# A change to a kernel

A Trainium2 kernel in Tile for eight cores. Each change is traced through the code before it is run; then its result is given, and at the end why.

## The inputs

From the reference program:

~~~python
kernel_name = 'mk_flamingo_gated_d1_seqx_r4_635fb9'
~~~

The reference program's inputs, by name, type and shape, before any split over the cores:

~~~text
x: bfloat16 [32, 128, 512]
ctx_512: bfloat16 [32, 128, 128]
g_xattn: bfloat16 [1]
g_ffn: bfloat16 [1]
L0_xattn_Wq: bfloat16 [2048, 512]
L0_xattn_w_kc_q: bfloat16 [16, 128, 384]
L0_xattn_w_kc_kv: bfloat16 [16, 128, 128]
L0_xattn_W_qr: bfloat16 [16, 384, 64]
L0_xattn_W_kr: bfloat16 [16, 128, 64]
L0_xattn_Wo: bfloat16 [512, 2048]
L0_ffn_router: bfloat16 [512, 8]
L0_ffn_w_up_gate: bfloat16 [8, 512, 704]
L0_ffn_w_down: bfloat16 [8, 352, 512]
L0_ffn_shared_w_up_gate: bfloat16 [512, 2816]
L0_ffn_shared_w_down: bfloat16 [1408, 512]
~~~

## The kernel

This version passes the check below.

~~~python
import numpy as np
import ml_dtypes
import concourse.bass as bass
from concourse import mybir
from concourse.kernels.custom_comms.mesh import tile_mesh_allgather_device
from concourse.libnrt import PhysicalAddress, get_dma_mask_from_physical, logical_to_physical_core_id
F32 = mybir.dt.float32
F16 = mybir.dt.float16
BF16 = mybir.dt.bfloat16
I32 = mybir.dt.int32
U32 = mybir.dt.uint32
ACT = mybir.ActivationFunctionType
ALU = mybir.AluOpType
AX = mybir.AxisListType
GROUPS = [list(range(8))]
NSTAT = 8
NOVF = 7
NBLK = NSTAT + NOVF
CAP = 1280.0
EPS = 1e-5
def input_shard_spec():
    all8 = ("core_a", "core_b", "hbm")
    return {
        "x": (all8, None, None),
        "ctx_512": (all8, None, None),
        "L0_xattn_Wq": (all8, None),
        "L0_xattn_w_kc_q": (all8, None, None),
        "L0_xattn_W_qr": (all8, None, None),
        "L0_xattn_w_kc_kv": (all8, None, None),
        "L0_xattn_Wo": (None, all8),
    }
def _tables():
    inv = 1.0 / 10000.0 ** (np.arange(0, 128, 2, dtype=np.float32) / 128)
    fr = np.arange(128, dtype=np.float32)[:, None] * inv[None]
    sin = np.repeat(np.sin(fr), 2, -1).astype(np.float32)
    cos = np.repeat(np.cos(fr), 2, -1).astype(np.float32)
    sinr = np.concatenate([-sin[:, :64], sin[:, 64:]], -1)
    ident = np.eye(128, dtype=np.float32)
    upper = (np.arange(128)[:, None] < np.arange(128)[None]).astype(np.float32)
    iota8 = np.tile(np.arange(8, dtype=np.float32)[None], (128, 1))
    iota16 = np.tile(np.arange(16, dtype=np.float32)[None], (128, 1))
    stat = np.tile(128.0 * np.arange(8, dtype=np.float32)[None], (128, 1))
    f32 = np.concatenate([cos, sinr, iota8, iota16, stat], 1).astype(np.float32)
    ones = np.ones((128, 128), np.float32)
    f16 = np.concatenate([ident, upper, ones], 1).astype(np.float16)
    mask = np.zeros((8, 16, 8, 8), np.float32)
    for r in range(8):
        mask[r, :, :r, :] = 1.0
    return f32, f16, ident.astype(ml_dtypes.bfloat16), mask.reshape(8, -1)
def _root_route(arm):
    rank = arm.logical % 8
    root = logical_to_physical_core_id(arm.logical - rank, arm.node_id_4, trn_type="TRN2")
    pa = PhysicalAddress.from_phys(root, node_id=arm.node_id_4)
    legal = get_dma_mask_from_physical(arm.pa.phys, root)
    picked = [e for e in range(16) if legal >> e & 1][:8]
    assert len(picked) == 8
    return rank, {"pid": pa.pnc, "routing_id": pa.rid, "dma_engine_mask": sum(1 << e for e in picked)}
def kernel(tc, ins, outs):
    nc = tc.nc
    out = outs[0]
    f32np, f16np, idbf_np, mask_np = _tables()
    c32_d = nc.inline_tensor(f32np, name="c32tab")
    c16_d = nc.inline_tensor(f16np, name="c16tab")
    idb_d = nc.inline_tensor(idbf_np, name="idbtab")
    msk_d = nc.inline_tensor(mask_np, name="msktab")
    def act_copy(o, i):
        return nc.scalar.activation(o, i, ACT.Copy)
    def dve_copy(o, i):
        return nc.vector.tensor_copy(o, i)
    def after(later, earlier):
        tc.add_manual_dep(later.ins, earlier.ins.name, mybir.DependencyInfo(mybir.DependencyClass.Sync, mybir.DependencyReason.DATA), reason="bulk load behind the exchanges")
    with (
        tc.tile_pool(name="per", bufs=1) as per,
        tc.tile_pool(name="wst", bufs=5) as wst,
        tc.tile_pool(name="dr", bufs=1, space=bass.MemoryType.DRAM) as dr,
        tc.psum_pool(name="ps", bufs=1) as psp,
    ):
        nbuf = {"sc": 4, "cx": 2, "tp": 1, "po": 1}
        def ps(shape, dt=F32, tag="sc"):
            return psp.tile(shape, dt, name=f"ps_{tag}", tag=tag, bufs=nbuf[tag])
        pre_cm = tc.tile_pool(name="att", bufs=1)
        att = pre_cm.__enter__()
        at2_cm = tc.tile_pool(name="at2", bufs=2)
        at2 = at2_cm.__enter__()
        pre_cm2 = tc.tile_pool(name="pre", bufs=1)
        pre = pre_cm2.__enter__()
        wkq = pre.tile([128, 2, 384], BF16, name="wkq")
        nc.sync.dma_start(out=wkq[:], in_=ins["L0_xattn_w_kc_q"].rearrange("h k q -> k h q"))
        idb = per.tile([128, 128], BF16, name="idb")
        nc.scalar.dma_start(out=idb[:], in_=idb_d[:, :])
        wqr = pre.tile([128, 2, 3, 64], BF16, name="wqr")
        nc.sync.dma_start(out=wqr[:], in_=ins["L0_xattn_W_qr"].rearrange("h (j q) r -> q h j r", q=128))
        wq = pre.tile([128, 2, 512], BF16, name="wq")
        nc.scalar.dma_start(out=wq[:], in_=ins["L0_xattn_Wq"].rearrange("(h k) d -> k h d", k=128))
        c32 = per.tile([128, 288], F32, name="c32")
        nc.scalar.dma_start(out=c32[:], in_=c32_d[:, :])
        cx = pre.tile([128, 4, 128], BF16, name="cx")
        nc.sync.dma_start(out=cx[:], in_=ins["ctx_512"].rearrange("t p d -> p t d"))
        c16 = per.tile([128, 384], F16, name="c16")
        nc.scalar.dma_start(out=c16[:], in_=c16_d[:, :])
        id16 = c16[:, 0:128]
        upper = c16[:, 128:256]
        ones = c16[:, 256:384]
        cosT = c32[:, 0:128]
        sinT = c32[:, 128:256]
        iota8 = c32[:, 256:264]
        iota16 = c32[:, 264:280]
        stat8 = c32[:, 280:288]
        xb = per.tile([128, 4, 512], BF16, name="xb")
        for t in range(0, 4, 2):
            nc.sync.dma_start(out=xb[:, t:t + 2], in_=ins["x"][t:t + 2].rearrange("t p d -> p t d"))
        wkr = pre.tile([128, 16, 64], BF16, name="wkr")
        nc.scalar.dma_start(out=wkr[:], in_=ins["L0_xattn_W_kr"].rearrange("h d r -> d h r"))
        gsc = per.tile([128, 2], BF16, name="gsc")
        nc.scalar.dma_start(out=gsc[:, 0:1], in_=ins["g_xattn"][:].partition_broadcast(128))
        nc.scalar.dma_start(out=gsc[:, 1:2], in_=ins["g_ffn"][:].partition_broadcast(128))
        wo = pre.tile([128, 4, 256], BF16, name="wo")
        wkv = pre.tile([128, 2, 128], BF16, name="wkv")
        rtr = per.tile([128, 4, 8], BF16, name="rtr")
        msk = per.tile([16, 64], F32, name="msk")
        pid = nc.sync.partition_id()
        mh = per.tile([128, 4], F32, name="mh")
        nc.gpsimd.memset(mh[:], -0.5)
        zt = per.tile([128, 512], F16, name="zt")
        nc.gpsimd.memset(zt[:], 0.0)
        one8 = per.tile([128, 8], F32, name="one8")
        nc.gpsimd.memset(one8[:], 1.0)
        xg = dr.tile([NBLK * 128, 512], F16, name="xg")
        og = dr.tile([NBLK * 128, 512], F16, name="og")
        x1 = per.tile([128, 4, 512], F32, name="x1")
        xn2 = per.tile([128, 4, 512], F16, name="xn2")
        xn2T = per.tile([128, 4, 512], F16, name="xn2T")
        wsu = per.tile([128, 4, 2816], BF16, name="wsu")
        wsd = per.tile([128, 11, 512], BF16, name="wsd")
        th = per.tile([128, 2], F32, name="th")
        def ln_stats(src, st, t):
            nc.vector.bn_stats(st[:, t, 0:6], src)
            nc.vector.bn_aggr(st[:, t, 6:8], st[:, t, 0:6])
        def rstd_of(st, t0, t1):
            nc.vector.tensor_scalar_add(st[:, t0:t1, 8:9], st[:, t0:t1, 7:8], EPS)
            nc.gpsimd.tensor_tensor(st[:, t0:t1, 9:10], st[:, t0:t1, 8:9], mh[:, t0:t1].unsqueeze(2), ALU.pow)
        order_cm = tc.manual_schedule(engines={mybir.EngineType.PE, mybir.EngineType.Activation, mybir.EngineType.DVE, mybir.EngineType.Pool})
        order_cm.__enter__()
        warm = per.tile([128, 8], F32, name="warm")
        nc.scalar.activation(warm[:], one8[:], ACT.Exp)
        kvr = att.tile([128, 4, 128], F16, name="kvr")
        ta = pre.tile([128, 4, 128], F32, name="ta")
        tb = pre.tile([128, 4, 128], F32, name="tb")
        nc.gpsimd.tensor_tensor(ta[:], cx[:], cosT.unsqueeze(1).to_broadcast([128, 4, 128]), ALU.mult)
        wkT = pre.tile([128, 6, 128], BF16, name="wkT")
        pt = ps([128, 6, 128], BF16)
        for h in range(2):
            for j in range(3):
                nc.tensor.transpose(pt[:, h * 3 + j, :], wkq[:, h, j * 128:(j + 1) * 128], idb[:])
        dve_copy(wkT[:], pt[:])
        pp = ps([128, 2, 64])
        for h in range(2):
            for j in range(3):
                nc.tensor.matmul(pp[:, h, :], wkT[:, h * 3 + j, :], wqr[:, h, j, :], start=(j == 0), stop=(j == 2))
        ph = pre.tile([128, 2, 64], F16, name="ph")
        dve_copy(ph[:], pp[:])
        pw = ps([128, 4, 2, 64])
        for c in range(4):
            for h in range(2):
                nc.tensor.matmul(pw[:, c, h, :], wq[:, h, c * 128:(c + 1) * 128], ph[:, h, :], start=True, stop=True)
        wf_m = pre.tile([128, 512], F16, name="wf_m")
        act_copy(wf_m[:], pw[:].rearrange("p c h r -> p (c h r)"))
        wf = pre.tile([128, 8, 512], F16, name="wf")
        tile_mesh_allgather_device(tc, wf[:], wf_m[:], "R p f -> S p R f", replica_groups=GROUPS)
        st1 = pre.tile([128, 4, 10], F32, name="st1")
        xn = pre.tile([128, 4, 512], F16, name="xn")
        xnT = pre.tile([128, 4, 512], F16, name="xnT")
        nc.vector.tensor_tensor(tb[:, :, 0:64], cx[:, :, 64:128], sinT[:, 0:64].unsqueeze(1).to_broadcast([128, 4, 64]), ALU.mult)
        nc.vector.tensor_tensor(tb[:, :, 64:128], cx[:, :, 0:64], sinT[:, 64:128].unsqueeze(1).to_broadcast([128, 4, 64]), ALU.mult)
        ln_stats(xb[:, 0, :], st1, 0)
        nc.vector.tensor_tensor(kvr[:], ta[:], tb[:], ALU.add)
        ln_stats(xb[:, 1, :], st1, 1)
        rstd_of(st1, 0, 2)
        kvT = pre.tile([128, 512], F16, name="kvT")
        pt = ps([128, 512], F16, "tp")
        for b in range(4):
            nc.tensor.transpose(pt[:, b * 128:(b + 1) * 128], kvr[:, b, :], id16)
        gate = dve_copy(kvT[:], pt[:])
        after(nc.sync.dma_start(out=wo[:], in_=ins["L0_xattn_Wo"].rearrange("(c p) k -> p c k", p=128)), gate)
        after(nc.sync.dma_start(out=wkv[:], in_=ins["L0_xattn_w_kc_kv"].rearrange("h k d -> k h d")), gate)
        krT = att.tile([128, 8, 512], F16, name="krT")
        qrT = att.tile([128, 8, 512], F16, name="qrT")
        ln_stats(xb[:, 2, :], st1, 2)
        ln_stats(xb[:, 3, :], st1, 3)
        rstd_of(st1, 2, 4)
        nc.scalar.activation(th[:], gsc[:], ACT.Tanh)
        for p in range(8):
            pk = ps([128, 512], F32, "cx" if p % 3 == 2 else "sc")
            nc.tensor.matmul(pk[:], wkr[:, 2 * p:2 * p + 2, :].rearrange("d h r -> d (h r)"), kvT[:], start=True, stop=True)
            act_copy(krT[:, p, :], pk[:])
        for t in range(4):
            nc.vector.tensor_scalar(xn[:, t, :], xb[:, t, :], st1[:, t, 6:7], st1[:, t, 9:10], ALU.subtract, ALU.mult)
        for cc in range(2):
            pt = ps([128, 2, 512], F16)
            for c2 in range(2):
                c = cc * 2 + c2
                for t in range(4):
                    nc.tensor.transpose(pt[:, c2, t * 128:(t + 1) * 128], xn[:, t, c * 128:(c + 1) * 128], id16)
            (dve_copy if cc == 0 else act_copy)(xnT[:, cc * 2:cc * 2 + 2, :], pt[:])
        woT = pre.tile([128, 2, 512], BF16, name="woT")
        pt = ps([128, 2, 512], BF16)
        for h in range(2):
            for c in range(4):
                nc.tensor.transpose(pt[:, h, c * 128:(c + 1) * 128], wo[:, c, h * 128:(h + 1) * 128], idb[:])
        act_copy(woT[:], pt[:])
        g_m = pre.tile([128, 1024], F16, name="g_m")
        gw = att.tile([128, 8, 1024], F16, name="gw")
        def fold_out():
            for h in range(2):
                pg = ps([128, 512])
                nc.tensor.matmul(pg[:], wkv[:, h, :], woT[:, h, :], start=True, stop=True)
                nc.scalar.activation(g_m[:, h * 512:(h + 1) * 512], pg[:], ACT.Copy, scale=th[:, 0:1])
            tile_mesh_allgather_device(tc, gw[:], g_m[:], "R p f -> S p R f", replica_groups=GROUPS, stream="g")
        def q_rope(p, copy):
            pq = ps([128, 512], F32, "cx")
            for c in range(4):
                nc.tensor.matmul(pq[:], wf[:, p, c * 128:(c + 1) * 128], xnT[:, c, :], start=(c == 0), stop=(c == 3))
            return copy(qrT[:, p, :], pq[:])
        st2 = per.tile([128, 4, 10], F32, name="st2")
        G = [dict() for _ in range(8)]
        B = [dict() for _ in range(4)]
        def scores(i):
            b, q4 = divmod(i, 2)
            sl = slice(b * 128, (b + 1) * 128)
            g = G[i]
            g["ex"] = at2.tile([128, 8, 128], F16, name="ex", bufs=3)
            for n in ("nmx", "sm", "rc"):
                g[n] = at2.tile([128, 8], F32, name=n, bufs=3)
            g["sc"] = [ps([128, 4, 128]), ps([128, 4, 128])]
            for p4 in range(4):
                p = q4 * 4 + p4
                for h2 in range(2):
                    nc.tensor.matmul(g["sc"][h2][:, p4, :], qrT[64 * h2:64 * h2 + 64, p, sl], krT[64 * h2:64 * h2 + 64, p, sl], start=True, stop=True)
        def maxes(i):
            g = G[i]
            for h2 in range(2):
                nc.vector.tensor_reduce(g["nmx"][:, h2 * 4:h2 * 4 + 4], g["sc"][h2][:], AX.X, ALU.max, negate=True)
        def exps(i, h2):
            g = G[i]
            for p4 in range(4):
                s = h2 * 4 + p4
                nc.scalar.activation(g["ex"][:, s, :], g["sc"][h2][:, p4, :], ACT.Exp, bias=g["nmx"][:, s:s + 1], accum_out=g["sm"][:, s:s + 1])
        def normalise(i, h2):
            g = G[i]
            if h2 == 0:
                g["an"] = at2.tile([128, 8, 128], F16, name="an")
            s4 = slice(h2 * 4, h2 * 4 + 4)
            nc.vector.reciprocal(g["rc"][:, s4], g["sm"][:, s4])
            nc.gpsimd.tensor_tensor(g["an"][:, s4, :], g["ex"][:, s4, :], g["rc"][:, s4].unsqueeze(2).to_broadcast([128, 4, 128]), ALU.mult)
        def transposes(i):
            g = G[i]
            pt = ps([128, 8, 128], F16, "tp")
            for s in range(8):
                nc.tensor.transpose(pt[:, s, :], g["an"][:, s, :], id16)
            g["aT"] = at2.tile([128, 8, 128], F16, name="aT")
            dve_copy(g["aT"][:], pt[:])
        def context(i):
            b, q4 = divmod(i, 2)
            g = G[i]
            if q4 == 0:
                B[b]["ct"] = at2.tile([128, 8, 2, 128], F16, name="ct")
            g["pc"] = []
            for hf in range(2):
                pc = ps([128, 4, 128], F32, "cx")
                nc.tensor.matmul(pc[:].rearrange("p a s -> p (a s)"), kvr[:, b, :], g["aT"][:, hf * 4:hf * 4 + 4, :].rearrange("p a s -> p (a s)"), start=True, stop=True)
                g["pc"].append(pc)
        def context_out(i):
            b, q4 = divmod(i, 2)
            for hf in range(2):
                (act_copy if hf or q4 else dve_copy)(B[b]["ct"][:, q4 * 4:q4 * 4 + 4, hf, :], G[i]["pc"][hf][:])
        def outproj(i):
            b, q4 = divmod(i, 2)
            if q4 == 0:
                B[b]["po"] = ps([128, 512], F32, "po")
            for n in range(8):
                p, hf = q4 * 4 + n % 4, n // 4
                nc.tensor.matmul(B[b]["po"][:], B[b]["ct"][:, p, hf, :], gw[:, p, hf * 512:hf * 512 + 512], start=(q4 == 0 and n == 0), stop=(q4 == 1 and n == 7))
        def residual(b):
            nc.vector.tensor_tensor(x1[:, b, :], B[b]["po"][:], xb[:, b, :], ALU.add)
        def ln2(b):
            ln_stats(x1[:, b, :], st2, b)
            rstd_of(st2, b, b + 1)
        def ln_apply(b):
            nc.vector.tensor_scalar(xn2[:, b, :], x1[:, b, :], st2[:, b, 6:7], st2[:, b, 9:10], ALU.subtract, ALU.mult)
        def ln_transpose(b):
            sl = slice(b * 128, (b + 1) * 128)
            pt = ps([128, 4, 128], F16, "tp")
            for c in range(4):
                nc.tensor.transpose(pt[:, c, :], xn2[:, b, c * 128:(c + 1) * 128], id16)
            (dve_copy if b == 3 else act_copy)(xn2T[:, :, sl], pt[:])
        mx = per.tile([128, 4, 8], F32, name="mx")
        mi = per.tile([128, 4, 8], U32, name="mi")
        oh = per.tile([128, 4, 2, 8], F32, name="oh")
        oc = per.tile([128, 9, 8], F16, name="oc")
        nc.gpsimd.memset(oc[:, 0, :], 0.0)
        def logits(t):
            pl = ps([128, 8], F32, "tp")
            for c in range(4):
                nc.tensor.matmul(pl[:], xn2T[:, c, t * 128:(t + 1) * 128], rtr[:, c, :], start=(c == 0), stop=(c == 3))
            nc.vector.max(mx[:, t, :], pl[:])
            nc.vector.max_index(mi[:, t, :], mx[:, t, :], pl[:])
            nc.vector.tensor_tensor(oh[:, t], iota8.unsqueeze(1).to_broadcast([128, 2, 8]), mi[:, t, 0:2].unsqueeze(2).to_broadcast([128, 2, 8]), ALU.is_equal)
            nc.vector.tensor_tensor(oc[:, 5 + t, :], oh[:, t, 0], oh[:, t, 1], ALU.add)
            nc.vector.tensor_tensor(oc[:, t + 1, :], oc[:, t, :], oc[:, 5 + t, :], ALU.add)
        S = [dict() for _ in range(11)]
        def shared_mm(j, s0, s1):
            for kind in (0, 1):
                if s0 == 0:
                    S[j][kind] = ps([128, 512], F32, "cx" if j == 2 else "sc")
                z = S[j][kind]
                o = 1408 * kind + j * 128
                for c in range(4):
                    nc.tensor.matmul(z[:, s0:s1], wsu[:, c, o:o + 128], xn2T[:, c, s0:s1], start=(c == 0), stop=(c == 3))
        W = [None] * NBLK
        late = {}
        def load_block_weights(b, e, eng):
            pool = late["pool"] if b % 8 >= 5 else wst
            wb = pool.tile([128, 4 * 704 + 3 * 512], BF16, name="wb")
            W[b] = wb
            return [
                eng.dma_start(out=wb[:, 0:2816].rearrange("p (c m) -> p c m", c=4), in_=ins["L0_ffn_w_up_gate"][e, :, :].rearrange("o (c p) m -> p (o c) m", p=128)),
                eng.dma_start(out=wb[:, 2816:3840].rearrange("p (c m) -> p c m", c=2), in_=ins["L0_ffn_w_down"][e, 0:256, :].rearrange("o (c p) m -> p (o c) m", p=128)),
                eng.dma_start(out=wb[0:96, 3840:4352], in_=ins["L0_ffn_w_down"][e, 256:352, :].rearrange("o p m -> (o p) m")),
            ]
        for p in range(4):
            gate = q_rope(p, dve_copy)
            if p == 0:
                fold_out()
        bulk = [
            nc.sync.dma_start(out=wsu[:], in_=ins["L0_ffn_shared_w_up_gate"].rearrange("(c p) m -> p c m", p=128)),
            nc.sync.dma_start(out=xg[:, :].rearrange("(b p) f -> p b f", p=128), in_=zt[:].unsqueeze(1).to_broadcast([128, NBLK, 512])),
            nc.sync.dma_start(out=rtr[:], in_=ins["L0_ffn_router"].rearrange("(c p) e -> p c e", p=128)),
            nc.sync.dma_start(out=msk[:], in_=msk_d[bass.ds(pid, 1), :].rearrange("o (p f) -> (o p) f", p=16)),
        ]
        for b in range(5):
            bulk += load_block_weights(b, slice(b, b + 1), nc.sync)
        bulk.append(nc.sync.dma_start(out=wsd[:], in_=ins["L0_ffn_shared_w_down"].rearrange("(j p) n -> p j n", p=128)))
        for load in bulk:
            after(load, gate)
        scores(0)
        maxes(0)
        for p in range(4, 8):
            q_rope(p, dve_copy if p > 4 else act_copy)
        for g in range(10):
            if g >= 4 and g % 2 == 0:
                residual((g - 4) // 2)
            if 1 <= g <= 8:
                transposes(g - 1)
            if g + 1 < 8:
                scores(g + 1)
            if g < 8:
                exps(g, 0)
                normalise(g, 0)
            if 1 <= g <= 8:
                context(g - 1)
            if g + 1 < 8:
                maxes(g + 1)
            if g < 8:
                exps(g, 1)
                normalise(g, 1)
            if 1 <= g <= 8:
                context_out(g - 1)
            if g >= 6 and g % 2 == 0:
                logits((g - 6) // 2)
            if g >= 8:
                shared_mm(g - 8, 0, 256)
            if g >= 5 and g % 2 == 1:
                ln_apply((g - 5) // 2)
            if g >= 2:
                outproj(g - 2)
            if g >= 5 and g % 2 == 1:
                ln_transpose((g - 5) // 2)
            if g >= 4 and g % 2 == 0:
                ln2((g - 4) // 2)
        residual(3)
        ln2(3)
        ln_apply(3)
        for j in range(2):
            shared_mm(j, 256, 384)
        logits(2)
        shared_mm(2, 0, 384)
        ln_transpose(3)
        for j in range(3):
            shared_mm(j, 384, 512)
        pre_cm2.__exit__(None, None, None)
        order_cm.__exit__(None, None, None)
        at2_cm.__exit__(None, None, None)
        pre_cm.__exit__(None, None, None)
        with tc.tile_pool(name="moe", bufs=1) as moe, tc.tile_pool(name="blk", bufs=3) as blk, tc.tile_pool(name="wst2", bufs=3) as wst2:
            late["pool"] = wst2
            for b in range(5, 8):
                load_block_weights(b, slice(b, b + 1), nc.sync)
            hsT = moe.tile([128, 11, 512], F16, name="hsT")
            def shared_act(j, spare_dve=False):
                sg = blk.tile([128, 512], F16, name="sg")
                nc.scalar.activation(sg[:], S[j][0][:], ACT.Silu)
                if spare_dve:
                    su = blk.tile([128, 512], F16, name="su")
                    act_copy(su[:], S[j][1][:])
                    nc.gpsimd.tensor_tensor(hsT[:, j, :], su[:], sg[:], ALU.mult)
                else:
                    nc.vector.tensor_tensor(hsT[:, j, :], S[j][1][:], sg[:], ALU.mult)
            logits(3)
            for j in range(3):
                shared_act(j, True)
            pr = ps([128, 5, 8], F32, "po")
            nc.tensor.matmul(pr[:, 4, :], ones, oc[:, 4, :], start=True, stop=True)
            nc.tensor.matmul(pr[:, 0:4, :].rearrange("p a e -> p (a e)"), ones, oc[:, 0:4, :].rearrange("p a e -> p (a e)"), start=True, stop=False)
            nc.tensor.matmul(pr[:, 0:4, :].rearrange("p a e -> p (a e)"), upper, oc[:, 5:9, :].rearrange("p a e -> p (a e)"), start=False, stop=True)
            shared_mm(3, 0, 512)
            rk = moe.tile([128, 5, 8], F32, name="rk")
            dve_copy(rk[:], pr[:])
            cnt = rk[:, 4, :]
            nb = moe.tile([128, 4, 8], F32, name="nb")
            nc.vector.tensor_scalar(nb[:, 0, :], cnt, 128.0, None, ALU.is_gt)
            for j in range(2, 4):
                nc.vector.scalar_tensor_tensor(nb[:, 0, :], cnt, 128.0 * j, nb[:, 0, :], ALU.is_gt, ALU.add)
            nc.vector.tensor_tensor_scan(nb[:, 1, :], one8[:], nb[:, 0, :], 0.0, ALU.mult, ALU.add)
            nc.vector.tensor_tensor(nb[:, 2, :], nb[:, 1, :], nb[:, 0, :], ALU.subtract)
            nc.vector.tensor_scalar(nb[:, 2, :], nb[:, 2, :], 128.0, 896.0, ALU.mult, ALU.add)
            nc.vector.tensor_tensor(nb[:, 3, :], nb[:, 2, :], stat8, ALU.subtract)
            sl4 = moe.tile([128, 4, 8], F32, name="sl4")
            nc.vector.scalar_tensor_tensor(sl4[:], rk[:, 0:4, :], 127.5, nb[:, 3, :].unsqueeze(1).to_broadcast([128, 4, 8]), ALU.is_ge, ALU.mult)
            nc.vector.tensor_tensor(sl4[:], sl4[:], rk[:, 0:4, :], ALU.add)
            nc.vector.tensor_tensor(sl4[:], sl4[:], stat8.unsqueeze(1).to_broadcast([128, 4, 8]), ALU.add)
            tmp = moe.tile([128, 4, 2, 8], F32, name="tmp")
            nc.vector.tensor_tensor(tmp[:], oh[:], sl4[:].unsqueeze(2).to_broadcast([128, 4, 2, 8]), ALU.mult)
            slf = moe.tile([128, 8], F32, name="slf")
            nc.vector.tensor_reduce(slf[:], tmp[:].rearrange("p t k e -> p (t k) e"), AX.X, ALU.add)
            sli = moe.tile([128, 8], I32, name="sli")
            dve_copy(sli[:], slf[:])
            scat = []
            for t in range(4):
                for k in range(2):
                    i = nc.gpsimd.indirect_dma_start(
                        out=xg[:, :], out_offset=bass.IndirectOffsetOnAxis(ap=sli[:, t * 2 + k:t * 2 + k + 1], axis=0),
                        in_=xn2[:, t, :], in_offset=None)
                    for j in scat:
                        tc.declare_no_dep(i.ins, j.ins, reason="rows of distinct slots")
                    scat.append(i)
            be = moe.tile([128, 8, 8], F32, name="be")
            nc.vector.tensor_tensor(be[:], iota16[:, 0:8].unsqueeze(2).to_broadcast([128, 8, 8]), nb[:, 1, :].unsqueeze(1).to_broadcast([128, 8, 8]), ALU.is_ge)
            bef = moe.tile([128, 8], F32, name="bef")
            nc.vector.tensor_reduce(bef[:], be[:], AX.X, ALU.add)
            bei = moe.tile([128, 8], I32, name="bei")
            nc.vector.tensor_scalar(bei[:], bef[:], 7.0, None, ALU.min)
            shared_act(3, True)
            cm = moe.tile([16, 8], F32, name="cm")
            dve_copy(cm[:], rk[0:16, 4, :])
            call = moe.tile([16, 8, 8], F32, name="call")
            tile_mesh_allgather_device(tc, call[:], cm[:], "R p f -> S p R f", replica_groups=GROUPS)
            for j in range(4, 9):
                shared_mm(j, 0, 512)
                shared_act(j)
            XB, XT, HT = {}, [None] * NBLK, [None] * NBLK
            def load_xg(q):
                n = min(2, NBLK - 2 * q)
                XB[q] = blk.tile([128, 2, 512], F16, name="xgb", bufs=4)
                nc.sync.dma_start(out=XB[q][:, 0:n, :], in_=xg[q * 256:q * 256 + n * 128, :].rearrange("(b p) f -> p b f", p=128))
            def stage_a(b):
                pt = ps([128, 4, 128], F16, "tp")
                for c in range(4):
                    nc.tensor.transpose(pt[:, c, :], XB[b // 2][:, b % 2, c * 128:(c + 1) * 128], id16)
                XT[b] = blk.tile([128, 4, 128], F16, name="xgT")
                dve_copy(XT[b][:], pt[:])
            def stage_b(b):
                wb = W[b]
                pgt = ps([128, 3, 128])
                pup = ps([128, 3, 128])
                for half, pz in ((0, pgt), (1, pup)):
                    for j in range(3):
                        for c in range(4):
                            o = c * 704 + half * 352 + j * 128
                            nc.tensor.matmul(pz[:, j, :], wb[:, o:o + 128], XT[b][:, c, :], start=(c == 0), stop=(c == 3))
                sgb = blk.tile([128, 3, 128], F16, name="sgb")
                nc.scalar.activation(sgb[:], pgt[:], ACT.Silu)
                HT[b] = blk.tile([128, 3, 128], F16, name="hT")
                nc.vector.tensor_tensor(HT[b][:], pup[:], sgb[:], ALU.mult)
            def stage_c(b):
                wb = W[b]
                pd = ps([128, 512], F32, "cx")
                for j in range(3):
                    k = 128 if j < 2 else 96
                    nc.tensor.matmul(pd[:], HT[b][0:k, j, :], wb[0:k, 2816 + j * 512:2816 + (j + 1) * 512], start=(j == 0), stop=(j == 2))
                ob = blk.tile([128, 512], F16, name="ob")
                act_copy(ob[:], pd[:])
                nc.scalar.dma_start(out=og[b * 128:(b + 1) * 128, :], in_=ob[:])
            for q in range(4):
                load_xg(q)
            stage_a(0)
            stage_a(1)
            for b in range(NBLK):
                if b % 2 == 0 and b // 2 + 4 < 8:
                    load_xg(b // 2 + 4)
                if b + 8 < NBLK:
                    j = b
                    e = nc.sync.value_load(bei[0:1, j:j + 1], min_val=0, max_val=7)
                    load_block_weights(b + 8, bass.ds(e, 1), nc.sync)
                stage_b(b)
                if b + 2 < NBLK:
                    stage_a(b + 2)
                if b >= 1:
                    stage_c(b - 1)
            stage_c(NBLK - 1)
            for j in range(9, 11):
                shared_mm(j, 0, 512)
                shared_act(j)
            cmk = moe.tile([16, 8, 8], F32, name="cmk")
            nc.vector.tensor_tensor(cmk[:], call[:], msk[:].rearrange("p (r e) -> p r e", r=8), ALU.mult)
            cps = moe.tile([16, 8], F32, name="cps")
            nc.vector.tensor_reduce(cps[:], cmk[:].rearrange("p r e -> p e r"), AX.X, ALU.add)
            e0 = moe.tile([16, 128], F32, name="e0")
            nc.vector.memset(e0[:], 0.0625)
            pv = ps([128, 8], F32, "po")
            nc.tensor.matmul(pv[:], e0[:], cps[:], start=True, stop=True)
            gp = moe.tile([128, 4, 8], F32, name="gp")
            nc.vector.tensor_tensor(gp[:], rk[:, 0:4, :], pv[:].unsqueeze(1).to_broadcast([128, 4, 8]), ALU.add)
            nc.vector.tensor_scalar(gp[:], gp[:], CAP - 0.5, None, ALU.is_lt)
            nc.vector.tensor_tensor(tmp[:], oh[:], gp[:].unsqueeze(2).to_broadcast([128, 4, 2, 8]), ALU.mult)
            vld = moe.tile([128, 4, 2], F32, name="vld")
            nc.vector.tensor_reduce(vld[:].rearrange("p t k -> p (t k)"), tmp[:].rearrange("p t k e -> p (t k) e"), AX.X, ALU.add)
            dl = moe.tile([128, 4], F32, name="dl")
            nc.vector.tensor_tensor(dl[:], mx[:, :, 0], mx[:, :, 1], ALU.subtract)
            tz = moe.tile([128, 4], F32, name="tz")
            nc.scalar.activation(tz[:], dl[:], ACT.Tanh, scale=0.5)
            wt = moe.tile([128, 4, 2], F32, name="wt")
            nc.vector.tensor_scalar(wt[:, :, 0], tz[:], 0.5, 0.5, ALU.mult, ALU.add)
            nc.vector.tensor_scalar(wt[:, :, 1], tz[:], -0.5, 0.5, ALU.mult, ALU.add)
            nc.vector.tensor_tensor(wt[:], wt[:], vld[:], ALU.mult)
            nc.vector.tensor_scalar(wt[:], wt[:], th[:, 1:2], None, ALU.mult)
            ok = {}
            for t in range(4):
                for k in range(2):
                    ok[t, k] = moe.tile([128, 512], F16, name=f"ok{t}{k}")
                    nc.gpsimd.indirect_dma_start(
                        out=ok[t, k][:], out_offset=None, in_=og[:, :],
                        in_offset=bass.IndirectOffsetOnAxis(ap=sli[:, t * 2 + k:t * 2 + k + 1], axis=0))
            fin = moe.tile([128, 4, 512], BF16, name="fin")
            every = moe.tile([128, 4, 8, 512], BF16, name="every")
            with tc.collective(replica_groups=GROUPS, shared_outs=[every[:]], sems=4) as cc:
                pd = []
                for t in range(4):
                    pd.append(ps([128, 512]))
                    for j in range(11):
                        nc.tensor.matmul(pd[t][:], hsT[:, j, t * 128:(t + 1) * 128], wsd[:, j, :], start=(j == 0), stop=(j == 10))
                for t in range(4):
                    acc = x1[:, t, :]
                    steps = [(pd[t][:], th[:, 1:2]), (ok[t, 0][:], wt[:, t, 0:1]), (ok[t, 1][:], wt[:, t, 1:2])]
                    if t >= 2:
                        steps = steps[1:] + steps[:1]
                    for i, (v, w) in enumerate(steps):
                        nc.vector.scalar_tensor_tensor(acc if i < 2 else fin[:, t, :], v, w, acc, ALU.mult, ALU.add)
                    for arm in tc.SwitchCoreId([mybir.EngineType.Pool, mybir.EngineType.SP]):
                        rank, route = _root_route(arm)
                        cc.remote_dma(every[:, t, rank, :], fin[:, t, :], remote_sem=cc.sems[t], **route)
                        if rank == 0:
                            cc.wait_inc(cc.sems[t], 64, acquire=[every[:, t]])
                            nc.sync.dma_start(out=out.rearrange("(r t) p f -> p r t f", t=4)[:, :, t, :], in_=every[:, t])
~~~

## The check

Each version is built for the chip and then run in the instruction-level simulator with its race detector on. The run must end, and the outputs must be finite and agree with the reference within bounds. A version can fail by a data race, a semaphore race, a deadlock, NaN or inf, wrong values, a read of memory that it has not written, or a refusal by the build. The simulator fills memory that was never written with NaN and refuses most reads of bytes that still belong to an earlier tile. Tile gives a tile its slot at its first write; tiles of one tag take their slots in the order in which the code first writes them, while other ready work may be reordered; a deadlock over slots is found when the kernel is built.

## Change 1, to the kernel above

~~~diff
--- before.py
+++ after.py
@@ -40,7 +40,7 @@
     iota8 = np.tile(np.arange(8, dtype=np.float32)[None], (128, 1))
     iota16 = np.tile(np.arange(16, dtype=np.float32)[None], (128, 1))
     stat = np.tile(128.0 * np.arange(8, dtype=np.float32)[None], (128, 1))
-    f32 = np.concatenate([cos, sinr, iota8, iota16, stat], 1).astype(np.float32)
+    f32 = np.concatenate([cos, sinr, iota8, iota16, stat, 896.0 - stat], 1).astype(np.float32)
     ones = np.ones((128, 128), np.float32)
     f16 = np.concatenate([ident, upper, ones], 1).astype(np.float16)
     mask = np.zeros((8, 16, 8, 8), np.float32)
@@ -92,7 +92,7 @@
         nc.sync.dma_start(out=wqr[:], in_=ins["L0_xattn_W_qr"].rearrange("h (j q) r -> q h j r", q=128))
         wq = pre.tile([128, 2, 512], BF16, name="wq")
         nc.scalar.dma_start(out=wq[:], in_=ins["L0_xattn_Wq"].rearrange("(h k) d -> k h d", k=128))
-        c32 = per.tile([128, 288], F32, name="c32")
+        c32 = per.tile([128, 296], F32, name="c32")
         nc.scalar.dma_start(out=c32[:], in_=c32_d[:, :])
         cx = pre.tile([128, 4, 128], BF16, name="cx")
         nc.sync.dma_start(out=cx[:], in_=ins["ctx_512"].rearrange("t p d -> p t d"))
@@ -106,6 +106,7 @@
         iota8 = c32[:, 256:264]
         iota16 = c32[:, 264:280]
         stat8 = c32[:, 280:288]
+        ovf8 = c32[:, 288:296]
         xb = per.tile([128, 4, 512], BF16, name="xb")
         for t in range(0, 4, 2):
             nc.sync.dma_start(out=xb[:, t:t + 2], in_=ins["x"][t:t + 2].rearrange("t p d -> p t d"))
@@ -273,11 +274,11 @@
             b, q4 = divmod(i, 2)
             for hf in range(2):
                 (act_copy if hf or q4 else dve_copy)(B[b]["ct"][:, q4 * 4:q4 * 4 + 4, hf, :], G[i]["pc"][hf][:])
-        def outproj(i):
+        def outproj(i, n0, n1):
             b, q4 = divmod(i, 2)
-            if q4 == 0:
+            if q4 == 0 and n0 == 0:
                 B[b]["po"] = ps([128, 512], F32, "po")
-            for n in range(8):
+            for n in range(n0, n1):
                 p, hf = q4 * 4 + n % 4, n // 4
                 nc.tensor.matmul(B[b]["po"][:], B[b]["ct"][:, p, hf, :], gw[:, p, hf * 512:hf * 512 + 512], start=(q4 == 0 and n == 0), stop=(q4 == 1 and n == 7))
         def residual(b):
@@ -288,11 +289,11 @@
         def ln_apply(b):
             nc.vector.tensor_scalar(xn2[:, b, :], x1[:, b, :], st2[:, b, 6:7], st2[:, b, 9:10], ALU.subtract, ALU.mult)
         def ln_transpose(b):
-            sl = slice(b * 128, (b + 1) * 128)
-            pt = ps([128, 4, 128], F16, "tp")
+            B[b]["lt"] = ps([128, 4, 128], F16, "tp" if b == 3 else "cx")
             for c in range(4):
-                nc.tensor.transpose(pt[:, c, :], xn2[:, b, c * 128:(c + 1) * 128], id16)
-            (dve_copy if b == 3 else act_copy)(xn2T[:, :, sl], pt[:])
+                nc.tensor.transpose(B[b]["lt"][:, c, :], xn2[:, b, c * 128:(c + 1) * 128], id16)
+        def ln_transpose_out(b):
+            dve_copy(xn2T[:, :, b * 128:(b + 1) * 128], B[b]["lt"][:])
         mx = per.tile([128, 4, 8], F32, name="mx")
         mi = per.tile([128, 4, 8], U32, name="mi")
         oh = per.tile([128, 4, 2, 8], F32, name="oh")
@@ -346,46 +347,59 @@
         maxes(0)
         for p in range(4, 8):
             q_rope(p, dve_copy if p > 4 else act_copy)
-        for g in range(10):
-            if g >= 4 and g % 2 == 0:
+        for g in range(9):
+            even = g % 2 == 0
+            if g >= 4 and even:
                 residual((g - 4) // 2)
-            if 1 <= g <= 8:
+            if g >= 1:
                 transposes(g - 1)
             if g + 1 < 8:
                 scores(g + 1)
             if g < 8:
                 exps(g, 0)
                 normalise(g, 0)
-            if 1 <= g <= 8:
+            if g >= 2:
+                outproj(g - 2, 0, 3)
+            if g >= 1:
                 context(g - 1)
             if g + 1 < 8:
                 maxes(g + 1)
+            if g >= 6 and even:
+                ln_transpose_out((g - 6) // 2)
             if g < 8:
                 exps(g, 1)
                 normalise(g, 1)
-            if 1 <= g <= 8:
+            if g >= 1:
                 context_out(g - 1)
-            if g >= 6 and g % 2 == 0:
+            if g >= 6 and even:
                 logits((g - 6) // 2)
-            if g >= 8:
-                shared_mm(g - 8, 0, 256)
-            if g >= 5 and g % 2 == 1:
+            if g == 8:
+                shared_mm(0, 0, 256)
+            if g >= 5 and not even:
                 ln_apply((g - 5) // 2)
             if g >= 2:
-                outproj(g - 2)
-            if g >= 5 and g % 2 == 1:
+                outproj(g - 2, 3, 8)
+            if g >= 5 and not even:
                 ln_transpose((g - 5) // 2)
-            if g >= 4 and g % 2 == 0:
+            if g >= 4 and even:
                 ln2((g - 4) // 2)
+        ln_apply(2)
+        outproj(7, 0, 8)
         residual(3)
+        ln_transpose(2)
+        ln_transpose_out(2)
         ln2(3)
-        ln_apply(3)
+        shared_mm(1, 0, 256)
         for j in range(2):
             shared_mm(j, 256, 384)
         logits(2)
+        ln_apply(3)
         shared_mm(2, 0, 384)
         ln_transpose(3)
-        for j in range(3):
+        ln_transpose_out(3)
+        shared_mm(0, 384, 512)
+        logits(3)
+        for j in range(1, 3):
             shared_mm(j, 384, 512)
         pre_cm2.__exit__(None, None, None)
         order_cm.__exit__(None, None, None)
@@ -405,7 +419,6 @@
                     nc.gpsimd.tensor_tensor(hsT[:, j, :], su[:], sg[:], ALU.mult)
                 else:
                     nc.vector.tensor_tensor(hsT[:, j, :], S[j][1][:], sg[:], ALU.mult)
-            logits(3)
             for j in range(3):
                 shared_act(j, True)
             pr = ps([128, 5, 8], F32, "po")
@@ -417,23 +430,22 @@
             dve_copy(rk[:], pr[:])
             cnt = rk[:, 4, :]
             nb = moe.tile([128, 4, 8], F32, name="nb")
+            rks = moe.tile([128, 4, 8], F32, name="rks")
+            sl4 = moe.tile([128, 4, 8], F32, name="sl4")
+            tmp = moe.tile([128, 4, 2, 8], F32, name="tmp")
+            sli = moe.tile([128, 8], I32, name="sli")
             nc.vector.tensor_scalar(nb[:, 0, :], cnt, 128.0, None, ALU.is_gt)
+            nc.vector.tensor_tensor(rks[:], rk[:, 0:4, :], stat8.unsqueeze(1).to_broadcast([128, 4, 8]), ALU.add)
             for j in range(2, 4):
                 nc.vector.scalar_tensor_tensor(nb[:, 0, :], cnt, 128.0 * j, nb[:, 0, :], ALU.is_gt, ALU.add)
             nc.vector.tensor_tensor_scan(nb[:, 1, :], one8[:], nb[:, 0, :], 0.0, ALU.mult, ALU.add)
             nc.vector.tensor_tensor(nb[:, 2, :], nb[:, 1, :], nb[:, 0, :], ALU.subtract)
-            nc.vector.tensor_scalar(nb[:, 2, :], nb[:, 2, :], 128.0, 896.0, ALU.mult, ALU.add)
-            nc.vector.tensor_tensor(nb[:, 3, :], nb[:, 2, :], stat8, ALU.subtract)
-            sl4 = moe.tile([128, 4, 8], F32, name="sl4")
+            nc.vector.scalar_tensor_tensor(nb[:, 3, :], nb[:, 2, :], 128.0, ovf8, ALU.mult, ALU.add)
             nc.vector.scalar_tensor_tensor(sl4[:], rk[:, 0:4, :], 127.5, nb[:, 3, :].unsqueeze(1).to_broadcast([128, 4, 8]), ALU.is_ge, ALU.mult)
-            nc.vector.tensor_tensor(sl4[:], sl4[:], rk[:, 0:4, :], ALU.add)
-            nc.vector.tensor_tensor(sl4[:], sl4[:], stat8.unsqueeze(1).to_broadcast([128, 4, 8]), ALU.add)
-            tmp = moe.tile([128, 4, 2, 8], F32, name="tmp")
+            nc.vector.tensor_tensor(sl4[:], sl4[:], rks[:], ALU.add)
             nc.vector.tensor_tensor(tmp[:], oh[:], sl4[:].unsqueeze(2).to_broadcast([128, 4, 2, 8]), ALU.mult)
-            slf = moe.tile([128, 8], F32, name="slf")
-            nc.vector.tensor_reduce(slf[:], tmp[:].rearrange("p t k e -> p (t k) e"), AX.X, ALU.add)
-            sli = moe.tile([128, 8], I32, name="sli")
-            dve_copy(sli[:], slf[:])
+            with nc.allow_low_precision("whole slot numbers below 1920"):
+                nc.vector.tensor_reduce(sli[:], tmp[:].rearrange("p t k e -> p (t k) e"), AX.X, ALU.add)
             scat = []
             for t in range(4):
                 for k in range(2):
~~~

### Trace

1. The hunks, in order.
 - `_tables`: eight columns `896.0 - stat` join `f32`; `c32` grows from 288 to 296 columns, and `ovf8 = c32[:, 288:296]`.
 - `outproj(i, n0, n1)`: the eight matmuls into tag `po` can be split.
 - `ln_transpose` splits. Tag becomes `cx` for b<3 and stays `tp` for b=3; `ln_transpose_out` copies on VectorE into `xn2T`.
 - Main loop: 9 trips instead of 10, with outproj split 0..3 and 3..8 around `context`.
 - Tail: `ln_apply(2)`, `outproj(7,0,8)`, `ln_transpose(2)`, `shared_mm(1,0,256)` and `logits(3)` move or are added.
 - Routing: `rks` is new, `slf` goes, `nb[:, 2]` is no longer rescaled, and the reduce writes int32 `sli` directly.

2. Table width. The pieces are cos 128, sinr 128, iota8 8, iota16 16, stat 8 and the new 8, which make 296. The tile is `[128, 296]` and the DMA copies `c32_d[:, :]` whole, so `ovf8` is written by the same load as `stat8`. SBUF grows by 32 bytes here and by 128 for `rks`, less 32 for `slf`, which is small.

3. Does the split outproj keep its accumulation? `po` is allocated when `q4 == 0 and n0 == 0`. At g=2, i=0: n=0..2 go first with start on n=0, then `context(1)` writes `cx` banks, then n=3..7 add. At g=3, i=1 has q4=1, so the old tile is reused and stop falls on n=7. At g=8, i=6 opens po for b=3; `outproj(7, 0, 8)` ends it after the loop. By the Trainium skill's PSUM page `first_mm` clears one bank in the written quadrants; the matmuls in between target other banks. The `ct` halves read at n=0..2 were written by `context_out(g-2)` in trip g-1.

4. Is `po` free when reopened earlier in the trip? At g=4, i=2 needs b=0's tile released by `residual(0)`, which stands at the top of g=4 and needs `outproj(1)` from g=3. At g=8 `residual(2)` needs `outproj(5)` from g=7. PE waits only on VectorE work already issued, so this is free of a cycle.

5. Tag `cx` has two slots; can the longer-lived `lt` deadlock it? At g=5 `context(4)` takes A and B, and `context_out(4)` frees both; `ln_transpose(0)` takes one, say A. At g=6 `context(5)` writes hf=0 into B, and hf=1 needs A, whose last reader `ln_transpose_out(0)` stands later in the code, after `maxes(7)`. PE stalls there.
 What VectorE has before that copy: `residual(1)` (outproj(3), done in g=5), the `aT` copy of `transposes(5)` (earlier on PE), the reciprocal of `normalise(6,0)` (ACT exps on scores(6) from g=5), and `maxes(7)` (scores(7), issued on PE before `context(5)`). ACT's earlier item is `context_out(4)`, already fed.

6. The buffers those instructions need must be free as well. `ex`, `nmx`, `sm`, `rc` have 3 buffers; index 7 needs index 4's released, which `normalise(4)` finished in g=4. `aT(5)` needs `aT(3)`, freed by `context(3)`. `sc` for scores(7) needs sc(5), freed by `exps(5)` on ACT. None needs `context(5)` hf=1. So VectorE reaches the copy, A is freed and PE resumes; the order differs from code order across engines only, while each engine's own order holds. At g=8 the same holds with `lt(1)` and `context(7)`, and no scores or exps precede it.

7. Are `xn2T` columns ready for each reader? At g=6 `ln_transpose_out(0)` precedes `logits(0)`. At g=8 `ln_transpose_out(1)` precedes `logits(1)` and `shared_mm(0,0,256)`. In the tail `ln_transpose_out(2)` precedes every read of 256:384, and `ln_transpose_out(3)` precedes the reads of 384:512 and `logits(3)`. `shared_mm(1,0,256)` reads columns written in g=6 and g=8.

8. LN chain: `ln2(2)` closes g=8, `ln_apply(2)` follows it. `ln2(3)` follows `residual(3)`, and `ln_apply(3)` precedes `ln_transpose(3)`. The oc chain runs logits 0, 1, 2, 3, so each `oc[:, t]` exists before its sum.

9. Slots in the tail. `shared_mm(0)` and `shared_mm(1)` take all four `sc`; sc(6) and sc(7) were freed by exps. `ln_transpose(2)` takes a `cx` slot freed by `context_out(7)`, and its copy stands before `shared_mm(2,0,384)`, which takes both. On `tp`: pl(2) is freed by `max_index`, lt(3) by its copy, then pl(3). VectorE order matches PE order throughout: logits(2), ln_apply(3), the copy, logits(3). Within each shared bank one column group ends before the next starts, so clearing has-written bits leaves finished sums intact.

10. Do the j=0..2 shared groups cover 0:512? j=0 and j=1 get 0:256, 256:384, 384:512; j=2 gets 0:384 and 384:512. Each tile is allocated when s0 == 0, once.

11. Routing arithmetic. Before: nb3 = 128·excl + 896 − stat. Now `scalar_tensor_tensor` gives excl·128 + (896 − stat), the same. `sl4` = flag·nb3 + (rk + stat), with `rks` written before use. Example: e=3, rank 130, excl 1 gives 640 + 130 + 384 = 1154 = 896 + 128 + 130, as before. `nb[:, 2]` has no other reader; `be` reads `nb[:, 1]`.

12. Is the int32 reduce legal and exact? The Trainium skill's VectorE page states fp32 internal compute, exact below 2^24 for integers; one nonzero slot number below 1920 is summed with zeros. The accumulator-read restriction on int32 concerns a different instruction from `tensor_reduce`. The low-precision check is opened by `nc.allow_low_precision(...)`. The scatter and gather read `sli` under the same name.

13. Weighing: the riskiest new access is the `lt` slot held in `cx` across `context`, and it is closed by `ln_transpose_out` on VectorE needing nothing from the stalled matmul. The residual uncertainty is the builder's acceptance of the int32 reduce and its slot handling. A pass is forecast.

Verdict before the run: it passes the check (chance of passing: 87 in 100).

### Result

The version passed the check.

## Why change 1 passed

A near version read memory that it had not written, or went out of bounds:

~~~text
concourse.bass_interp.WorkerFailure: Worker process crashed during simulation: 1 (exit code 1), 2 (exit code 1), 3 (exit code 1), 4 (exit code 1), 5 (exit code 1), 6 (exit code 1), 7 (exit code 1), 8 (exit code 1)
Worker 1 raised RuntimeError: Attempt to read data for sbuf tensor xn2T_152 (id: 25) accessed memory that's partially uninitialized
(The other workers' errors are in this exception's `raised`, and on stderr.)
~~~

From that version to this one:

~~~diff
--- before.py
+++ after.py
@@ -359,6 +359,4 @@
                 exps(g, 0)
                 normalise(g, 0)
-            if g == 8:
-                shared_mm(0, 0, 256)
             if g >= 2:
                 outproj(g - 2, 0, 3)
@@ -376,4 +374,6 @@
             if g >= 6 and even:
                 logits((g - 6) // 2)
+            if g == 8:
+                shared_mm(0, 0, 256)
             if g >= 5 and not even:
                 ln_apply((g - 5) // 2)
~~~

The place most easily broken is the first shared up-projection. `shared_mm(0, 0, 256)` reads `xn2T[:, c, 0:256]`, the columns of token blocks 0 and 1. Block 1's columns are now written only by `ln_transpose_out(1)`, which the loop calls at g=8 under `if g >= 6 and even:`. In this version `if g == 8: shared_mm(0, 0, 256)` stands after that copy and after `logits(1)`, so the read follows the write in the code, and the dependency is recorded.

The near version put the same two lines ahead of `outproj(g - 2, 0, 3)` in trip g=8, before `ln_transpose_out(1)`. Columns 0:128 had been written at g=6, but 128:256 had not. The message fits exactly: `xn2T_152` "accessed memory that's partially uninitialized".

The deciding rule comes from the check: a matmul such as those of `shared_mm` may not read memory never written. Tile draws dependencies from tile access history, so a read coded before its write gets no wait for that write.

The longer hold of a `cx` slot by `B[b]["lt"]` also closes: the `dve_copy` in `ln_transpose_out` depends on transposes of the trip before, not on the stalled second matmul of `context`.

On a chip. No chip run of this version is shown, and a pass in the simulator leaves that open.

The trace in hindsight. The forecast was right. Step 7 decided it: at g=8 `ln_transpose_out(1)` precedes `shared_mm(0,0,256)`. Step 9's "takes a `cx` slot freed by `context_out(7)`" holds: the two `context(7)` tiles of g=8 are the last in `cx` before it. Step 12's sum holds: `oh` leaves at most one nonzero term per slot row, and none for slot 0. Step 8 omits that `ln_apply(2)` stands before `outproj(7, 0, 8)`, which changes nothing. Step 13 named the `cx` hold as the riskiest access, where the near run failed on the order closed in step 7. The pass settles the builder doubts left open in step 13, the int32 reduce and the slots.

To carry over. When a copy that fills a shared tile is split off and moved later in a software-pipelined loop, check for each reader, trip by trip, that every column range it reads is written earlier in the code.
